# A change to a kernel

A Trainium2 kernel in raw Bass. Each change is traced through the code before it is run; then its result is given, and at the end why.

## The inputs

From the reference program:

~~~python
kernel_name = 'mk_adaln_ffn_d2_seqx_r8_da0e74'
~~~

The reference program's inputs, by name, type and shape:

~~~text
x: float32 [128, 32, 128]
fside_BxS_0: float32 [128, 32]
cond_1024: float32 [128, 128]
L0_ffn_gate_weight: float32 [8, 128]
L0_ffn_gate_bias: float32 [8]
L0_ffn_up_weights: float32 [8, 64, 128]
L0_ffn_down_weights: float32 [8, 128, 64]
L0_ffn_shared_up_weight: float32 [256, 128]
L0_ffn_shared_down_weight: float32 [128, 256]
L1_cond_Wz: float32 [256, 128]
L1_cond_bz: float32 [128]
L1_cond_Wr: float32 [256, 128]
L1_cond_br: float32 [128]
L1_cond_Wh: float32 [256, 128]
L1_cond_bh: float32 [128]
L1_cond_Wp: float32 [128, 128]
L1_cond_bp: float32 [128]
L1_ffn_ln1_w: float32 [128]
L1_ffn_ln1_b: float32 [128]
L1_ffn_w_qkv: float32 [128, 384]
L1_ffn_w_proj: float32 [128, 128]
L1_ffn_ln2_w: float32 [128]
L1_ffn_ln2_b: float32 [128]
L1_ffn_gate_w: float32 [128, 8]
L1_ffn_gate_b: float32 [8]
L1_ffn_w1: float32 [8, 128, 512]
L1_ffn_w2: float32 [8, 512, 128]
~~~

## The kernel

This version passes the check below. Parts that the changes do not touch are left out, as marked.

~~~python
import concourse.bass as bass
from concourse import mybir
from contextlib import ExitStack
F32 = mybir.dt.float32
BF16 = mybir.dt.bfloat16
I32 = mybir.dt.int32
ALU = mybir.AluOpType
ACT = mybir.ActivationFunctionType
AX = mybir.AxisListType
P = 128
B, N, D = 128, 32, 128
T = B * N
G = T // P
BG = P // N
MU, TOL, EPS, ITERS = 0.1, 1e-9, 1e-12, 31
class Memory:
    def __init__(self, nc, ctx):
        self.nc, self.ctx = nc, ctx
    def sb(self, name, shape, dt=F32):
        return self.ctx.enter_context(self.nc.sbuf_tensor(name, shape, dt))
    def ps(self, name, shape, dt=F32):
        return self.ctx.enter_context(self.nc.psum_tensor(name, shape, dt))
    def sem(self, name):
        return self.ctx.enter_context(self.nc.semaphore(name))
class Chain:
    def __init__(self, eng, sem, start=0):
        self.eng, self.sem, self.n = eng, sem, start
    def step(self, ins):
        ins.then_inc(self.sem, 1)
        self.n = self.n + 1
        self.eng.wait_ge(self.sem, self.n)
class Constants:
    def __init__(self, mem):
        self.ident = mem.sb("ident", [P, P])
        self.ones = mem.sb("ones", [P, P])
HALVES = 2
HG = G // HALVES
HBT = B // HALVES
TJ = 4
def sinkhorn(nc, io, consts, K, KT, u_last, v_last, early, x_n):
    ident, ones = consts.ident, consts.ones
    LOADS = 4
    GL, BL, W = G // LOADS, B // LOADS, T // LOADS
    TI = HG // TJ
    WIDE = 32
    with ExitStack() as ctx:
        mem = Memory(nc, ctx)
# ... lines 48 to 52 left out
        c_t = mem.sb("c_t", [P, B])
# ... lines 54 to 67 left out
        v_hist = mem.sb("v_hist", [P, ITERS + 1, B])
# ... lines 69 to 75 left out
        ps_t = [mem.ps(f"ps_vt{h}", [P, 512]) for h in range(HALVES)]
        ps_u = [mem.ps(f"ps_u{h}", [P, 512]) for h in range(HALVES)]
# ... lines 78 to 84 left out
        v_mm, v_den, t_mm, v_ready, u_mm, inv_done, u_ready, v_kept, u_kept = (
# ... lines 86 to 89 left out
        Kv = K[:].rearrange("p (g m) -> p g m", m=D)
# ... lines 91 to 94 left out
        with nc.Block() as block:
            @block.sync
            def _(sp):
                sp.dma_start(r_t[:], io["r_t"]).then_inc(s["cr_in"], 16)
                sp.dma_start(c_t[:], io["cond_t"]).then_inc(s["cr_in"], 16)
                for c in range(LOADS):
                    sp.dma_start(Kv[:, c * GL:(c + 1) * GL, :], xv[:, c * GL:(c + 1) * GL, :]).then_inc(x_in[c], 16)
                for c in range(LOADS):
                    sp.dma_start(KT[:, c * W:(c + 1) * W], io["x_t"][:, c * W:(c + 1) * W]).then_inc(xt_in[c], 16)
                sp.wait_ge(u_mm[1], 2)
                sp.dma_start(early.wx[:], io["gru_wx"].rearrange("(g p) d -> p g d", p=P)).then_inc(early.gru_in, 16)
                sp.dma_start(early.wh[:], io["gru_wh"].rearrange("(g p) d -> p g d", p=P)).then_inc(early.gru_in, 16)
                sp.dma_start(early.wp[:], io["gru_wp"]).then_inc(early.gru_in, 16)
                sp.dma_start(early.bias[:], io["gru_b"]).then_inc(early.gru_in, 16)
                sp.dma_start(early.h_in[:], io["cond_t"]).then_inc(early.gru_in, 16)
                sp.dma_start(early.up[:], io["up0_t"]).then_inc(early.ffn_in, 16)
                sp.dma_start(early.down[:], io["down0_t"].rearrange("(j p) d -> p j d", p=P)).then_inc(early.ffn_in, 16)
                sp.dma_start(x_n[:], io["x_nt"]).then_inc(early.ffn_in, 16)
                sp.dma_start(early.gate_w[:], io["gate_w0_t"]).then_inc(early.gate_in, 16)
                sp.dma_start(early.gate_b[:], io["gate_b0"].broadcast_to([P, 8])).then_inc(early.gate_in, 16)
            @block.gpsimd
            def _(pool):
# ... lines 117 to 140 left out
                with nc.gpsimd.Fori(0, ITERS) as i:
# ... lines 142 to 145 left out
                    for h in range(HALVES):
                        gs = slice(h * HG, (h + 1) * HG)
# ... lines 148 to 150 left out
            def _(act):
                fn = nc.scalar.activation
                for c in range(LOADS):
                    act.wait_ge(x_in[c], 16)
                    fn(K[:, c * W:(c + 1) * W], K[:, c * W:(c + 1) * W], ACT.Exp, scale=-1.0 / MU).then_inc(s["k_exp"], 1)
                for c in range(LOADS):
                    act.wait_ge(xt_in[c], 16)
                    fn(KT[:, c * W:(c + 1) * W], KT[:, c * W:(c + 1) * W], ACT.Exp, scale=-1.0 / MU).then_inc(s["kt_exp"], 1)
                act.wait_ge(s["made"], 15)
                for h in range(HALVES):
                    act.sem_inc(v_kept[h], 1)
                with nc.scalar.Fori(0, ITERS) as i:
                    act.wait_ge(s["diffed"], i + 1)
                    fn(over[:, 0, :], u_diff[:], ACT.Abs).then_inc(s["u_read"], 1)
                    act.wait_ge(s["u_read"], i + 2)
                    fn(over[:, 1, :], over[:, 0, :], ACT.Relu, bias=neg_tol[:],
                       accum_out=moved[:, bass.ds(i, 1)]).then_inc(s["judged"], 1)
                    act.wait_ge(s["judged"], i + 1)
                    for h in range(HALVES):
                        act.wait_ge(v_ready[h], i + 1)
                        nc.scalar.copy(v_hist[:, i + 1, h * HBT:(h + 1) * HBT], v_cur[:, h, :]).then_inc(v_kept[h], 1)
            @block.tensor
            def _(pe):
                mm = nc.tensor.matmul
# ... lines 175 to 209 left out
            def _(dve):
# ... lines 211 to 224 left out
                for h in range(HALVES):
                    gs = slice(h * HG, (h + 1) * HG)
# ... lines 227 to 230 left out
                tt(r_blk[:], r_t[:, :, None].broadcast_to([P, G, BG]),
                   own_batch[:, None, :].broadcast_to([P, G, BG]), ALU.mult).then_inc(s["dve"], 1)
# ... lines 233 to 236 left out
                def scale_by_c(n):
                    dve.wait_ge(s["kt_exp"], n + 1)
                    here = KTv[:, n * BL:(n + 1) * BL, :]
                    tt(here, here, c_t[:, n * BL:(n + 1) * BL, None].broadcast_to([P, BL, N]), ALU.mult).then_inc(s["kt_scaled"], 1)
# ... lines 241 to 243 left out
                def invert(h, i):
                    dve.wait_ge(t_mm[h], i + 1)
                    dve.wait_ge(v_kept[h], i + 1)
                    v.reciprocal(v_cur[:, h, :], ps_t[h][:, 0:HBT]).then_inc(v_ready[h], 1)
                def rows(h, i, c):
                    gs = slice(h * HG, (h + 1) * HG)
                    dve.wait_ge(u_mm[h], i + 1)
                    dve.wait_ge(u_kept[h], i + 1)
                    c.step(tt(den_u[:, h, :], rows_u[h][:, :, 0], least[:, gs], ALU.max))
                    v.reciprocal(inv_u[:, h, :], den_u[:, h, :]).then_inc(inv_done[h], 1)
                    dve.wait_ge(inv_done[h], i + 1)
                    tt(diagonal(h), inv_u[:, h, :].rearrange("p (j i) -> p j i", i=TI)[:, :, :, None].broadcast_to([P, TJ, TI, BG]),
                       r_blk[:, gs, :].rearrange("p (j i) b -> p j i b", i=TI), ALU.mult).then_inc(u_ready[h], 1)
# ... lines 257 to 275 left out
        with nc.Block() as block:
            @block.tensor
            def _(pe):
                nc.tensor.matmul(ps_s[0:1, 0:ITERS], ones[:, 0:1], moved[:], start=True, stop=True).then_inc(s["overs"], 1)
            @block.vector
            def _(dve):
                v = nc.vector
                c = Chain(dve, s["kdone"])
                dve.wait_ge(s["overs"], 1)
                c.step(v.tensor_scalar(still[:, 0, :], ps_s[0:1, 0:ITERS], 0.0, float(2 * ITERS), ALU.is_gt, ALU.mult))
                c.step(v.tensor_tensor(still[:, 1, :], still[:, 0, :], rounds[:], ALU.add))
# ... lines 287 to 294 stand in the diff
        self.wh = mem.sb("gru_wh", [P, 3, D])
        self.wp = mem.sb("gru_wp", [P, D])
        self.bias = mem.sb("gru_b", [P, 4])
        self.h_in = mem.sb("h_in", [P, B])
        self.up = mem.sb("up0", [P, 6 * P])
        self.down = mem.sb("down0", [P, 6, D])
        self.gate_w = mem.sb("gate_w0", [P, 8])
        self.gate_b = mem.sb("gate_b0", [P, 8])
        self.prefer = mem.sb("prefer0", [P, 8])
        self.gru_in = mem.sem("gru_in")
        self.ffn_in = mem.sem("ffn_in")
        self.gate_in = mem.sem("gate_in")
        self.pref = mem.sem("pref")
class LateWeights:
    COUNT = 6
    def __init__(self, mem):
# ... lines 311 to 316 left out
        self.gate_w = mem.sb("gate_w1", [P, 8])
        self.gate_b = mem.sb("gate_b1", [P, 8])
        self.ln1_wb = mem.sb("ln1_wb", [P, 2])
        self.ln2_wb = mem.sb("ln2_wb", [P, 2])
        self.loaded = mem.sem("late_in")
class Schedule:
    J, JR, STEPS = 6, 4, 4
# ... lines 324 to 366 stand in the diff
    E, GE = 8, 4
# ... lines 368 to 396 stand in the diff
        zh = mem.sb("zh", [P, B])
        kept = mem.sb("kept", [P, B])
        fresh = mem.sb("fresh", [P, B])
        ps_h = [mem.ps(f"ps_h{k}", [P, W]) for k in range(2)]
        ps_y = [mem.ps(f"ps_y{k}", [P, W]) for k in range(2)]
        ps_r = mem.ps("ps_gr", [P, 512])
# ... lines 403 to 420 stand in the diff
            mem.sem("g_" + n) for n in ("gates_mm", "c_mm", "p_mm", "r_done", "z_done", "c_done", "h_done", "rh_done",
                                        "y_done", "own"))
# ... lines 423 to 444 stand in the diff
                        sp.dma_start(w2[:], io["w2"]).then_inc(w_ready, 16)
                sp.dma_start(late.w_qkv[:].rearrange("p k d -> p (k d)"), io["w_qkv"]).then_inc(late.loaded, 16)
                sp.dma_start(late.w_proj[:, 0:D], io["w_proj"]).then_inc(late.loaded, 16)
                sp.dma_start(late.gate_w[:], io["gate_w1"]).then_inc(late.loaded, 16)
# ... lines 449 to 475 stand in the diff
                    j = ORDER[k]
                    if p >= 2:
                        pe.wait_ge(relu_done, S.relus[p - 2])
                    mm(ps_h[p % 2][:], up[:, j * P:(j + 1) * P], pt_n[:, q * W:(q + 1) * W], start=True, stop=True).then_inc(h_mm, 1)
                def output(p):
                    q, k = divmod(p, J)
                    if k == 0 and q >= 2:
                        pe.wait_ge(y_read, q - 1)
                    if p < S.UPS_FIRST and S.shared[p]:
# ... lines 485 to 491 stand in the diff
                            hidden(p)
                        else:
                            output(p)
                def from_x(t):
                    if t % STEPS == 0:
                        pe.wait_ge(y_read, t // STEPS + 1)
                    if t >= 1:
                        pe.wait_ge(z_done, t)
                    mm(ps_r[:, 0:B], wx[:, R, :], x1[:, :, t, :], start=True, stop=False)
# ... lines 501 to 524 stand in the diff
                    slots = S.slots[t]
                    if k == 0:
                        if q >= 1:
                            pe.wait_ge(h_done, q)
                        h = quarters(h_in)
                    else:
                        pe.wait_ge(y_done, t)
                        h = ys[:, :, t - 1, :]
                    mm(ps_r[:, 0:B], wh[:, R, :], h, start=False, stop=True).then_inc(gates_mm, 1)
                    mm(ps_z[:, 0:B], wh[:, Z, :], h, start=False, stop=True).then_inc(gates_mm, 1)
                    ffn(slots[:1])
                    pe.wait_ge(rh_done, t + 1)
                    mm(ps_c[t % 2][:, 0:B], wh[:, C, :], rh[:], start=False, stop=True).then_inc(c_mm, 1)
                    if t + 1 < N:
                        from_x(t + 1)
                    ffn(slots[1:2])
                    if k == STEPS - 1 and q < QS - 1:
                        pe.wait_ge(y_done, t + 1)
                        mm(ps_p[:, 0:B], wp[:], ys[:, :, t, :], start=True, stop=True).then_inc(p_mm, 1)
                    ffn(slots[2:])
            @block.scalar
# ... lines 546 to 583 stand in the diff
                    act.wait_ge(gates_mm, t * 2 + 1)
                    fn(gate[:, R, :], ps_r[:, 0:B], ACT.Sigmoid, bias=bias[:, R:R + 1]).then_inc(r_done, 1)
                    act.wait_ge(gates_mm, t * 2 + 2)
                    fn(gate[:, Z, :], ps_z[:, 0:B], ACT.Sigmoid, bias=bias[:, Z:Z + 1]).then_inc(z_done, 1)
                    act.wait_ge(c_mm, t + 1)
                    fn(gate[:, C, :], ps_c[t % 2][:, 0:B], ACT.Tanh, bias=bias[:, C:C + 1]).then_inc(c_done, 1)
                    ops = S.act_at[t]
                    if k == STEPS - 1 and q < QS - 1:
                        ffn(ops[:1])
                        act.wait_ge(p_mm, q + 1)
                        fn(h_in[:], ps_p[:, 0:B], ACT.Tanh, bias=bias[:, 3:4]).then_inc(h_done, 1)
                        ffn(ops[1:])
                    else:
                        ffn(ops)
            @block.vector
            def _(dve):
                v = nc.vector
# ... lines 601 to 679 stand in the diff
                    dve.wait_ge(r_done, t + 1)
                    if k == 0:
# ... lines 682 to 684 left out
                    else:
                        dve.wait_ge(y_done, t)
                        h = ys[:, :, t - 1, :]
                    tt(quarters(rh), quarters(gate[:, R, :]), h, ALU.mult).then_inc(rh_done, 1)
                    dve.wait_ge(z_done, t + 1)
                    c.step(tt(quarters(zh), quarters(gate[:, Z, :]), h, ALU.mult))
                    c.step(tt(quarters(kept), h, quarters(zh), ALU.subtract))
# ... lines 692 to 698 stand in the diff
class NormStats:
    def __init__(self, mem, name):
# ... lines 701 to 714 left out
        c.step(v.scalar_tensor_tensor(out=self.var[:], in0=self.var[:], scalar=1.0 / D, in1=self.a[:],
                                      op0=ALU.mult, op1=ALU.add))
# ... lines 717 to 722 left out
WIDE = D + 8
TC = 4
CHUNKS = N // TC
def norm_first(nc, io, consts, ys, x1, xn_t, rows, late):
    ident = consts.ident
    with ExitStack() as ctx:
        mem = Memory(nc, ctx)
        st = NormStats(mem, "ln1")
        wb = late.ln1_wb
# ... lines 732 to 735 left out
        ps_x = [mem.ps(f"ps_x{k}", [P, TC * B]) for k in range(2)]
        y_mm, y_out, r_mm, r_out, stats, own, act_own, rooted, xh_done, x_mm, x_out, gate_in, g_mm, g_out = (
            mem.sem("a_" + n) for n in ("y_mm", "y_out", "r_mm", "r_out", "stats", "own", "act_own", "rooted", "xh_done", "x_mm", "x_out",
                                        "gate_in", "g_mm", "g_out"))
        def batches(t, g):
            return t[:, :, :, g].rearrange("p q n -> p (q n)")
        with nc.Block() as block:
            @block.tensor
            def _(pe):
                mm = nc.tensor.matmul
                pe.wait_ge(gate_in, 1)
                mm(ps_g[:, 0:8], consts.ones[:], late.gate_scaled[:], start=True, stop=True).then_inc(g_mm, 1)
                pe.wait_ge(gate_in, 2)
                for c in range(CHUNKS):
                    if c >= 2:
                        pe.wait_ge(y_out, c - 1)
                    for k in range(TC):
                        at = (k % 2) * WIDE
# ... lines 754 to 756 left out
                for c in range(CHUNKS):
# ... lines 758 to 761 left out
                    for k in range(TC):
                        at = (k % 2) * D
# ... lines 764 to 777 left out
            def _(act):
# ... lines 779 to 808 left out
            def _(dve):
# ... lines 810 to 831 left out
E_MOE, HID = 8, 4 * D
# ... lines 833 to 835 left out
SLOTS = E_MOE * CAP
# ... lines 837 to 853 left out
        self.first = [sum(self.SIZES[:n]) for n in range(len(self.SIZES))]
        self.last = [f + k - 1 for f, k in zip(self.first, self.SIZES)]
def attend_and_route(nc, io, consts, xn_t, rows, late, tables, sorted_x):
    ident, ones = consts.ident, consts.ones
    E = E_MOE
    CB = 8
    NC = B // CB
    GR = CB // BG
    J, R, DK = 4, 4, 8
    DE = DK + 1
# ... lines 864 to 866 left out
    S = RouteGroups()
    GROUPS = len(S.SIZES)
    PAIR = 2 * S.SIZES[0]
    IDLE = S.IDLE
    w_qkv, w_proj, gate_b = late.w_qkv, late.w_proj, late.gate_b
    with ExitStack() as ctx:
        mem = Memory(nc, ctx)
# ... lines 874 to 877 left out
        warm = mem.sb("warm", [P, 1])
# ... lines 879 to 886 left out
        on = mem.sb("on", [P, 2, CT])
# ... lines 888 to 895 left out
        prefer = mem.sb("prefer1", [P, E])
        before = mem.sb("before", [P, P], BF16)
# ... lines 898 to 905 left out
        logits = mem.sb("logits1", [P, G, E])
        gate_bias = mem.sb("gate_bias", [P, E])
        top = mem.sb("top1", [P, G])
        eq = mem.sb("eq1", [P, G, E])
        hot = mem.sb("hot1", [P, PAIR, E], BF16)
        slot = mem.sb("slot1", [P, G])
        count = mem.sb("count1", [P, E])
# ... lines 913 to 927 left out
        ps_t = mem.ps("ps_pt", [P, J * P])
# ... lines 929 to 944 left out
        with nc.Block() as block:
            @block.gpsimd
            def _(pool):
# ... lines 948 to 1024 left out
            def _(sp):
                sp.wait_ge(made, FILL - 1)
                sp.dma_start(sorted_x.rearrange("(e s) w -> s e w", s=CAP)[0:P],
                             tables.nobody[:, None, :].broadcast_to([P, E, ROW])).then_inc(tables.filled, 16)
            @block.tensor
            def _(pe):
                mm = nc.tensor.matmul
# ... lines 1032 to 1049 left out
                def scores(c):
# ... lines 1051 to 1074 left out
                def mix(c, k):
                    pe.wait_ge(t_out, c * 2 + 2)
                    pe.wait_ge(v_out, c + 1)
                    for g in range(GR):
                        for j in range(J):
                            for q in range(BG):
                                at = (g * J + j) * R * DE
# ... lines 1082 to 1180 left out
                def output(c):
                    act.wait_ge(ot_mm, c + 1)
                    if c >= 2:
                        act.wait_ge(p_mm, c - 1)
                    nc.scalar.copy(o_t[:, c % 2, :], ps_ot).then_inc(ot_out, 1)
# ... lines 1186 to 1343 left out
def experts(nc, io, consts, late, tables, w1, w2, w_ready, sorted_x):
    ident = consts.ident
    ln2_wb = late.ln2_wb
    E = E_MOE
# ... lines 1348 to 1352 left out
        mem = Memory(nc, ctx)
# ... lines 1354 to 1362 left out
        ps_h = [mem.ps(f"m_h{k}", [P, HID]) for k in range(2)]
        ps_y = [mem.ps(f"m_y{k}", [P, 512]) for k in range(2)]
        loaded = [mem.sem(f"m_loaded{k}") for k in range(BUFS)]
        stored = [mem.sem(f"m_stored{k}") for k in range(BUFS)]
        xh_out, x_mm, x_out, w_near, h_mm, h_out, y_mm, r_out, y_out = (
            mem.sem("m_" + n) for n in ("xh_out", "x_mm", "x_out", "w_near", "h_mm", "h_out", "y_mm", "r_out", "y_out"))
# ... lines 1369 to 1372 left out
            def _(sp):
                sp.wait_ge(tables.sent, 16 * N)
                sp.wait_ge(tables.filled, 16)
                for d in range(TILES):
                    k = d % BUFS
                    at = sp.value_load(tables.base_i[0:1, d:d + 1], min_val=0, max_val=SLOTS - P)
                    if d >= BUFS:
                        sp.wait_ge(stored[k], 16 * (d // BUFS))
                    sp.dma_start(xt[:, k, :], sorted_x[bass.ds(at, P), :]).then_inc(loaded[k], 16)
            @block.gpsimd
            def _(pool):
                for d in range(TILES):
                    k = d % BUFS
                    pool.wait_ge(y_out, d + 1)
                    pool.wait_ge(r_out, 2 * d + 2)
                    nc.gpsimd.indirect_dma_start(out, bass.IndirectOffsetOnAxis(ap=token_i[:, d:d + 1], axis=0),
                                                 yb[:, k, :], None, bounds_check=T - 1, oob_is_err=False).then_inc(stored[k], 16)
                for k in range(BUFS):
                    pool.wait_ge(stored[k], 16 * ((TILES - 1 - k) // BUFS + 1))
# ... lines 1392 to 1495 left out
        buf_a = keep.sb("buf_a", [P, T])
# ... lines 1497 to 1500 left out
        u_last = keep.sb("u_last", [P, G])
        v_last = keep.sb("v_last", [P, B])
        early, late = EarlyWeights(keep), LateWeights(keep)
# ... lines 1504 to 1509 left out
        ys = buf_a[:].rearrange("p (q n g) -> p q n g", q=BG, n=N)
# ... lines 1511 to 1556 left out
~~~

## The check

Each version is built for the chip and then run in the instruction-level simulator with its race detector on. The run must end, and the outputs must be finite and agree with the reference within bounds. A version can fail by a data race, a semaphore race, a deadlock, NaN or inf, wrong values, a read of memory that it has not written, or a refusal by the build. The simulator fills memory that was never written with NaN and refuses most reads of bytes that still belong to an earlier tile.

## Change 1, to the kernel above

~~~diff
--- before.py
+++ after.py
@@ -287,8 +287,8 @@
                 c.step(v.tensor_reduce(stop[:], still[:, 1, :], AX.X, ALU.min))
                 c.step(v.tensor_scalar(stop_i[:], stop[:], float(ITERS), None, ALU.min))
                 k = v.value_load(stop_i[0:1, 0:1], min_val=0, max_val=ITERS)
+                c.step(v.tensor_copy(v_last[:], v_hist[:, k, :]))
                 c.step(v.tensor_tensor(u_last[:], u_hist[:, k + 1, :], kinv[:], ALU.mult))
-                c.step(v.tensor_tensor(v_last[:], v_hist[:, k, :], c_t[:], ALU.mult))
 class EarlyWeights:
     def __init__(self, mem):
         self.wx = mem.sb("gru_wx", [P, 3, D])
@@ -324,43 +324,52 @@
     ORDER = (4, 5, 0, 1, 2, 3)
     QS = N // STEPS
     PAIRS = QS * J
-    UPS_FIRST = 12
-    DOWNS_FIRST = 8
-    ACT_CAP = 3
+    UPS_FIRST = 24
+    LEAD_DOWNS = (0, 1, 6, 7, 2, 3, 4, 5)
     RELUS = 3
+    NEXT = 2
     def __init__(self):
-        ups = [("up", p) for p in range(self.UPS_FIRST, self.PAIRS)]
-        downs = [("down", p) for p in range(self.DOWNS_FIRST, self.PAIRS)]
-        left = []
-        for k in range(max(len(ups), len(downs))):
-            left += ups[k:k + 1] + downs[k:k + 1]
-        self.slots = [left[3 * t:3 * t + 3] for t in range(N)]
-        self.shared = [self.ORDER[p % self.J] >= self.JR for p in range(self.PAIRS)]
+        J, STEPS = self.J, self.STEPS
+        self.shared = [self.ORDER[p % J] >= self.JR for p in range(self.PAIRS)]
+        ups = list(range(self.UPS_FIRST, self.PAIRS))
+        downs = [p for p in range(self.PAIRS) if p not in self.LEAD_DOWNS]
+        self.slots = []
+        for t in range(N):
+            here = []
+            for s in range(3 if t % 2 else 2):
+                behind = (t + 1) // STEPS + 1
+                due = [p for p in downs if p // J <= behind]
+                if ups and (s == 0 or not due):
+                    here.append(("up", ups.pop(0)))
+                elif due:
+                    here.append(("down", downs.pop(0)))
+            self.slots.append(here)
+        assert not ups and not downs
         self.act_at = [[] for _ in range(N)]
-        self.gate_at = [[] for _ in range(N + 1)]
+        self.gate_at = [[] for _ in range(N)]
         self.add_at = [[] for _ in range(N)]
-        waiting, carried = [], []
+        self.late = []
         for t in range(N):
-            fresh = carried
-            carried = []
-            for k, (what, p) in enumerate(self.slots[t]):
-                if what == "up":
-                    (fresh if k == 0 else carried).append(p)
-                elif p % self.J == self.J - 1:
-                    self.add_at[t].append(p // self.J)
-            waiting += [("relu", p) for p in fresh] + [("square", p) for p in fresh if not self.shared[p]]
-            self.act_at[t], waiting = waiting[:self.ACT_CAP], waiting[self.ACT_CAP:]
-            self.gate_at[t if t >= N - 2 * self.STEPS else t + 1] += [p for what, p in self.act_at[t] if what == ("relu" if self.shared[p] else "square")]
-        assert not waiting and not carried
+            for s, (what, p) in enumerate(self.slots[t]):
+                at = t if s == 0 else t + 1
+                if what == "up" and self.shared[p]:
+                    self.act_at[at].append(("relu", p))
+                    self.gate_at[at + 1].append(p)
+                elif what == "up":
+                    self.act_at[at] += [("relu", p), ("square", p)]
+                elif not self.shared[p]:
+                    (self.gate_at[t - self.NEXT] if t >= self.NEXT else self.late).append(p)
+                if what == "down" and p % J == J - 1:
+                    self.add_at[t].append(p // J)
         lead = list(range(self.UPS_FIRST))
-        late = [p for p in lead if not self.shared[p]]
-        self.relus = self.count([lead] + [[p for what, p in ops if what == "relu"] for ops in self.act_at])
-        self.squares = self.count([lead] + [[p for what, p in ops if what == "square"] for ops in self.act_at])
-        self.late = late[self.JR:self.JR + 2]
-        self.late_at = [late[self.JR + 2 + k:self.JR + 3 + k] for k in range(N)]
-        self.gates = self.count([late[:self.JR + 2]] + [x + y for x, y in zip(self.late_at, self.gate_at)])
-    def count(self, groups):
-        order = [p for group in groups for p in group]
+        self.relu_order = lead + [p for ops in self.act_at for what, p in ops if what == "relu"]
+        self.relus = self.count(self.relu_order)
+        self.squares = self.count(lead + [p for ops in self.act_at for what, p in ops if what == "square"])
+        first = [p for p in self.LEAD_DOWNS if not self.shared[p]]
+        self.gates = self.count(first + self.late + [p for group in self.gate_at for p in group])
+        self.last_gate = [max(self.gates[p] for p in range(q * J, q * J + J) if not self.shared[p]) for q in range(self.QS)]
+        self.ys = self.count(list(self.LEAD_DOWNS) + [p for group in self.slots for what, p in group if what == "down"])
+    def count(self, order):
         return {p: k + 1 for k, p in enumerate(order)}
 def plan_ffn_gru(nc, io, consts, K, KT, u_last, v_last, pt_n, x_n, x1, ys, early, late, w1, w2, w_ready):
     ident = consts.ident
@@ -368,29 +377,33 @@
     CH = 4
     W = 512
     CB = CH * BG
+    CHS = G // CH
+    PARTS = 2
+    TP = N // PARTS
     Z, R, C = range(3)
     S = Schedule()
-    J, JR, STEPS, QS, PAIRS, ORDER = S.J, S.JR, S.STEPS, S.QS, S.PAIRS, S.ORDER
-    SLOTS_H = S.UPS_FIRST + 2
+    J, JR, STEPS, QS, ORDER = S.J, S.JR, S.STEPS, S.QS, S.ORDER
+    SLOTS_H = S.UPS_FIRST
     wx, wh, wp, bias, h_in, up, down = early.wx, early.wh, early.wp, early.bias, early.h_in, early.up, early.down
     gate_w, gate_b, prefer = early.gate_w, early.gate_b, early.prefer
     cw_d = nc.dram_tensor("cw_d", (E, T), F32, kind="Internal").ap()
     with ExitStack() as ctx:
         mem = Memory(nc, ctx)
-        scores = mem.sb("scores", [P, G, E])
-        biased = mem.sb("biased", [P, G, E])
-        pair_hi = mem.sb("pair_hi", [P, 2 * G, 2])
-        pair_lo = mem.sb("pair_lo", [P, 2 * G, 2])
-        best = mem.sb("best", [P, 2 * G])
-        second = mem.sb("second", [P, 2 * G])
-        third = mem.sb("third", [P, 2 * G])
-        gmask = mem.sb("gmask", [P, G, 2])
-        eq = mem.sb("eq", [P, G, E])
-        top = mem.sb("top", [P, G])
-        hot = mem.sb("hot", [P, 2, G, E])
-        cw = mem.sb("cw", [P, G, E])
+        scores = mem.sb("scores", [P, N, E])
+        biased = mem.sb("biased", [P, TP, E])
+        pair_hi = mem.sb("pair_hi", [P, 2 * TP, 2])
+        pair_lo = mem.sb("pair_lo", [P, 2 * TP, 2])
+        best = mem.sb("best", [P, 2 * TP])
+        second = mem.sb("second", [P, 2 * TP])
+        third = mem.sb("third", [P, 2 * TP])
+        gmask = mem.sb("gmask", [P, TP, 2])
+        eq = mem.sb("eq", [P, TP, E])
+        top = mem.sb("top", [P, TP])
+        hot = mem.sb("hot", [P, 2, TP, E])
+        cw = mem.sb("cw", [P, N, E])
+        warm = mem.sb("warm0", [P, 8])
         relu = mem.sb("relu", [P, S.RELUS, W])
-        act2 = mem.sb("act2", [P, SLOTS_H, W])
+        act2 = mem.sb("act2", [P, SLOTS_H - T // W, W])
         cw_b = mem.sb("cw_b", [P, 2, JR, W])
         gate = mem.sb("gate", [P, 3, B])
         rh = mem.sb("rh", [P, B])
@@ -403,18 +416,20 @@
         ps_z = mem.ps("ps_gz", [P, 512])
         ps_c = [mem.ps(f"ps_gc{k}", [P, 512]) for k in range(2)]
         ps_p = ps_c[1]
-        ps_t = ps_c
-        ps_l = ps_r[:, 0:G * E].rearrange("p (g e) -> p g e", e=E)
-        ps_w = (ps_z, ps_c[0], ps_c[1])
+        ps_u = ps_c
+        ps_l = [t[:, 0:TP * E].rearrange("p (n e) -> p n e", e=E) for t in (ps_z, ps_r)]
+        ps_w = (ps_c[0], ps_c[1], ps_z)
         cw_t = K[0:E, :]
-        cw_nb = cw_t.rearrange("e (n b) -> e n b", b=B)
         pt_nb = pt_n[:].rearrange("p (n b) -> p n b", b=B)
-        scaled, t_mm, pt_ready, turned, l_mm, scored, dve_s, weighed, w_mm, w_even, w_odd, w_out, w_back0, w_back1 = (
-            mem.sem("p_" + n) for n in ("scaled", "t_mm", "pt_ready", "turned", "l_mm", "scored", "dve", "weighed", "w_mm",
-                                        "w_even", "w_odd", "w_out", "w_back0", "w_back1"))
+        timed, u_mm, pt_ready, l_mm, scored, dve_s, weighed, w_mm, w_first, w_second, w_out, w_back0, w_back1 = (
+            mem.sem("p_" + n) for n in ("timed", "u_mm", "pt_ready", "l_mm", "scored", "dve", "weighed", "w_mm",
+                                        "w_first", "w_second", "w_out", "w_back0", "w_back1"))
         w_back = (w_back0, w_back1)
         def quarters(t):
             return t[:].rearrange("p (q g) -> p q g", q=BG)
+        def held(p):
+            k = p % SLOTS_H
+            return KT[:, k * W:(k + 1) * W] if k < T // W else act2[:, k - T // W, :]
         h_mm, y_mm, relu_done, squared, gated, y_read = (
             mem.sem("f_" + n) for n in ("h_mm", "y_mm", "relu_done", "squared", "gated", "y_read"))
         gates_mm, c_mm, p_mm, r_done, z_done, c_done, h_done, rh_done, y_done, own = (
@@ -423,22 +438,25 @@
         with nc.Block() as block:
             @block.sync
             def _(sp):
-                sp.wait_ge(w_even, G // CH // 2)
-                sp.wait_ge(w_odd, G // CH // 2)
                 def repeat(q):
                     tok = slice(q * W, (q + 1) * W)
                     for half in range(2):
                         sp.dma_start(cw_b[half * 64:half * 64 + 64, q % 2],
                                      cw_d[:, tok].rearrange("(j h) w -> h j w", h=2)[half][None].broadcast_to([64, JR, W])
                                      ).then_inc(w_back[q % 2], 16)
+                sp.wait_ge(w_first, 1)
                 sp.dma_start(cw_d[:, 0:W], cw_t[:, 0:W]).then_inc(w_out, 16)
                 sp.wait_ge(w_out, 16)
                 repeat(0)
-                sp.dma_start(cw_d[:, W:T], cw_t[:, W:T]).then_inc(w_out, 16)
+                sp.wait_ge(w_first, 4)
+                sp.dma_start(cw_d[:, W:4 * W], cw_t[:, W:4 * W]).then_inc(w_out, 16)
                 sp.wait_ge(w_out, 32)
-                for q in range(1, QS):
-                    if q >= 2:
-                        sp.wait_ge(gated, S.gates[(q - 1) * J - 1])
+                repeat(1)
+                sp.wait_ge(w_second, 4)
+                sp.dma_start(cw_d[:, 4 * W:T], cw_t[:, 4 * W:T]).then_inc(w_out, 16)
+                sp.wait_ge(w_out, 48)
+                for q in range(2, QS):
+                    sp.wait_ge(gated, S.last_gate[q - 2])
                     repeat(q)
                     if q == 3:
                         sp.dma_start(w1[:], io["w1"]).then_inc(w_ready, 16)
@@ -449,27 +467,35 @@
                 sp.dma_start(late.gate_b[:], io["gate_b1"].broadcast_to([P, 8])).then_inc(late.loaded, 16)
                 sp.dma_start(late.ln1_wb[:], io["ln1_wb"]).then_inc(late.loaded, 16)
                 sp.dma_start(late.ln2_wb[:], io["ln2_wb"]).then_inc(late.loaded, 16)
+            @block.gpsimd
+            def _(pool):
+                for c in range(CHS):
+                    here = KT[:, c * W:(c + 1) * W].rearrange("p (b n) -> p b n", n=N)
+                    nc.gpsimd.tensor_tensor(here, here, v_last[:, c * CB:(c + 1) * CB, None].broadcast_to([P, CB, N]),
+                                            ALU.mult).then_inc(timed, 1)
             @block.tensor
             def _(pe):
                 mm = nc.tensor.matmul
-                def turn_plan(c):
-                    pe.wait_ge(scaled, c + 1)
+                def spread_u(c):
                     if c >= 2:
                         pe.wait_ge(pt_ready, c - 1)
-                    for gg in range(c * CH, (c + 1) * CH):
-                        last = nc.tensor.transpose(ps_t[c % 2][:, (gg - c * CH) * P:(gg - c * CH + 1) * P],
-                                                   K[:, gg * P:(gg + 1) * P], ident[:])
-                    last.then_inc(t_mm, 1)
-                def logits(c):
-                    pe.wait_ge(pt_ready, c + 1)
-                    for gg in range(c * CH, (c + 1) * CH):
-                        last = mm(ps_l[:, gg, :], KT[:, gg * P:(gg + 1) * P], gate_w[:], start=True, stop=True)
+                    for k in range(CH):
+                        g = c * CH + k
+                        last = nc.tensor.transpose(ps_u[c % 2][:, k * P:(k + 1) * P], u_last[:, g:g + 1].broadcast_to([P, P]), ident[:])
+                    last.then_inc(u_mm, 1)
+                def logits(q):
+                    part, first = divmod(q * STEPS, TP)
+                    for k in range(STEPS):
+                        n = q * STEPS + k
+                        last = mm(ps_l[part][:, first + k, :], pt_n[:, n * B:(n + 1) * B], gate_w[:], start=True, stop=True)
                     last.then_inc(l_mm, 1)
-                def turn_weights(c):
-                    if c >= 3:
-                        pe.wait_ge(w_odd if c % 2 == 0 else w_even, (c - 3) // 2 + 1)
-                    for g in range(CH):
-                        last = nc.tensor.transpose(ps_w[c % 3][0:E, g * P:(g + 1) * P], cw[:, c * CH + g, :], ident[:])
+                def turn_weights(q):
+                    if q >= 3 and q < 7:
+                        pe.wait_ge(w_first, q - 2)
+                    if q == 7:
+                        pe.wait_ge(w_second, 1)
+                    for k in range(STEPS):
+                        last = nc.tensor.transpose(ps_w[q % 3][0:E, k * B:(k + 1) * B], cw[:, q * STEPS + k, :], ident[:])
                     last.then_inc(w_mm, 1)
                 def hidden(p):
                     q, k = divmod(p, J)
@@ -485,7 +511,7 @@
                         pe.wait_ge(squared, S.squares[p])
                     else:
                         pe.wait_ge(gated, S.gates[p])
-                    mm(ps_y[q % 2][:], down[:, ORDER[k], :], act2[:, p % SLOTS_H, :], start=k == 0, stop=k == J - 1).then_inc(y_mm, 1)
+                    mm(ps_y[q % 2][:], down[:, ORDER[k], :], held(p), start=k == 0, stop=k == J - 1).then_inc(y_mm, 1)
                 def ffn(slots):
                     for what, p in slots:
                         if what == "up":
@@ -501,24 +527,35 @@
                     mm(ps_z[:, 0:B], wx[:, Z, :], x1[:, :, t, :], start=True, stop=False)
                     mm(ps_c[t % 2][:, 0:B], wx[:, C, :], x1[:, :, t, :], start=True, stop=False)
                 pe.wait_ge(early.gate_in, 32)
-                for c in range(G // CH):
-                    turn_plan(c)
-                    if c >= 1:
-                        logits(c - 1)
-                logits(G // CH - 1)
+                for c in range(CHS):
+                    spread_u(c)
                 pe.wait_ge(early.ffn_in, 48)
-                pe.wait_ge(turned, G // CH)
-                for p in range(S.UPS_FIRST):
-                    hidden(p)
-                for p in (0, 1):
-                    output(p)
+                pe.wait_ge(pt_ready, CHS)
+                for q in range(QS):
+                    logits(q)
+                    hidden(q)
+                hidden(QS)
+                hidden(QS + 1)
                 pe.wait_ge(weighed, 1)
                 pe.wait_ge(scored, 1)
-                for c in range(G // CH):
-                    turn_weights(c)
-                for p in range(2, S.DOWNS_FIRST):
+                for q in range(QS // 2):
+                    turn_weights(q)
+                for p in range(QS + 2, 16):
+                    hidden(p)
+                for p in S.LEAD_DOWNS[:4]:
                     output(p)
+                pe.wait_ge(weighed, 2)
+                for q in range(QS // 2, QS):
+                    turn_weights(q)
+                for p in range(16, 20):
+                    hidden(p)
+                for p in S.LEAD_DOWNS[4:]:
+                    output(p)
+                for p in range(20, S.UPS_FIRST):
+                    hidden(p)
                 pe.wait_ge(early.gru_in, 80)
+                pe.wait_ge(w_second, 4)
+                pe.wait_ge(scored, 2)
                 from_x(0)
                 for t in range(N):
                     q, k = divmod(t, STEPS)
@@ -546,38 +583,44 @@
             def _(act):
                 fn = nc.scalar.activation
                 def rectify(p):
+                    n = S.relus[p]
                     act.wait_ge(h_mm, p + 1)
-                    if p >= S.RELUS:
-                        before = p - S.RELUS
-                        if before in S.squares:
-                            act.wait_ge(squared, S.squares[before])
+                    if n > S.RELUS:
+                        taken = S.relu_order[n - S.RELUS - 1]
+                        if taken in S.squares:
+                            act.wait_ge(squared, S.squares[taken])
                         else:
-                            act.wait_ge(gated, S.gates[before])
-                    fn(relu[:, p % S.RELUS, :], ps_h[p % 2][:], ACT.Relu).then_inc(relu_done, 1)
+                            act.wait_ge(gated, S.gates[taken])
+                    fn(relu[:, n % S.RELUS, :], ps_h[p % 2][:], ACT.Relu).then_inc(relu_done, 1)
                 def square(p):
-                    act.wait_ge(relu_done, S.relus[p])
+                    n = S.relus[p]
+                    act.wait_ge(relu_done, n)
                     if p >= SLOTS_H:
-                        act.wait_ge(y_mm, p - SLOTS_H + 1)
-                    fn(act2[:, p % SLOTS_H, :], relu[:, p % S.RELUS, :], ACT.Square).then_inc(squared, 1)
+                        act.wait_ge(y_mm, S.ys[p - SLOTS_H])
+                    fn(held(p), relu[:, n % S.RELUS, :], ACT.Square).then_inc(squared, 1)
                 def ffn(ops):
                     for what, p in ops:
                         if what == "relu":
                             rectify(p)
                         else:
                             square(p)
-                for c in range(G // CH):
-                    act.wait_ge(pt_ready, c + 1)
-                    nc.scalar.copy(pt_nb[:, :, c * CB:(c + 1) * CB].rearrange("p n b -> p b n"),
-                                   KT[:, c * CH * P:(c + 1) * CH * P].rearrange("p (b n) -> p b n", n=N)).then_inc(turned, 1)
-                act.wait_ge(l_mm, G // CH)
-                fn(scores[:], ps_l, ACT.Sigmoid).then_inc(scored, 1)
-                for p in range(S.UPS_FIRST):
+                act.wait_ge(early.gate_in, 32)
+                fn(warm[:], gate_b[:], ACT.Sigmoid)
+                for p in range(QS + 2):
                     rectify(p)
                     square(p)
-                for c in range(0, G // CH, 2):
-                    act.wait_ge(w_mm, c + 1)
-                    nc.scalar.copy(cw_nb[:, :, c * CB:(c + 1) * CB],
-                                   ps_w[c % 3][0:E, :].rearrange("e (b n) -> e n b", n=N)).then_inc(w_even, 1)
+                    if p == 4:
+                        act.wait_ge(l_mm, QS // 2)
+                        fn(scores[:, 0:TP, :], ps_l[0], ACT.Sigmoid).then_inc(scored, 1)
+                    if p == QS:
+                        act.wait_ge(l_mm, QS)
+                        fn(scores[:, TP:N, :], ps_l[1], ACT.Sigmoid).then_inc(scored, 1)
+                for q in range(QS // 2):
+                    act.wait_ge(w_mm, q + 1)
+                    nc.scalar.copy(cw_t[:, q * W:(q + 1) * W], ps_w[q % 3][0:E, :]).then_inc(w_first, 1)
+                for p in range(QS + 2, S.UPS_FIRST):
+                    rectify(p)
+                    square(p)
                 act.wait_ge(early.gru_in, 80)
                 for t in range(N):
                     q, k = divmod(t, STEPS)
@@ -601,79 +644,80 @@
                 tt = v.tensor_tensor
                 def gating(p):
                     q, k = divmod(p, J)
-                    here = act2[:, p % SLOTS_H, :]
                     if S.shared[p]:
                         dve.wait_ge(relu_done, S.relus[p])
                         if p >= SLOTS_H:
-                            dve.wait_ge(y_mm, p - SLOTS_H + 1)
-                        r = relu[:, p % S.RELUS, :]
-                        tt(here, r, r, ALU.mult).then_inc(gated, 1)
+                            dve.wait_ge(y_mm, S.ys[p - SLOTS_H])
+                        r = relu[:, S.relus[p] % S.RELUS, :]
+                        tt(held(p), r, r, ALU.mult).then_inc(gated, 1)
                     else:
                         dve.wait_ge(squared, S.squares[p])
                         dve.wait_ge(w_back[q % 2], 32 * (q // 2) + 32)
-                        tt(here, here, cw_b[:, q % 2, ORDER[k], :], ALU.mult).then_inc(gated, 1)
+                        tt(held(p), held(p), cw_b[:, q % 2, ORDER[k], :], ALU.mult).then_inc(gated, 1)
                 def add(q):
-                    dve.wait_ge(y_mm, (q + 1) * J)
+                    dve.wait_ge(y_mm, S.ys[q * J + J - 1])
                     tt(x1[:, :, q * STEPS:(q + 1) * STEPS, :].rearrange("p q n g -> p n q g"),
                        ps_y[q % 2][:].rearrange("p (n q g) -> p n q g", q=BG, n=STEPS),
                        x_n[:, q * W:(q + 1) * W].rearrange("p (n q g) -> p n q g", q=BG, n=STEPS), ALU.add).then_inc(y_read, 1)
-                Kv = K[:].rearrange("p (g m) -> p g m", m=D)
-                for c in range(G // CH + 1):
-                    if c < G // CH:
-                        tt(Kv[:, c * CH:(c + 1) * CH, :], Kv[:, c * CH:(c + 1) * CH, :],
-                           u_last[:, c * CH:(c + 1) * CH, None].broadcast_to([P, CH, D]), ALU.mult).then_inc(scaled, 1)
-                    if c >= 1:
-                        b = c - 1
-                        dve.wait_ge(t_mm, b + 1)
-                        tt(KT[:, b * W:(b + 1) * W].rearrange("p (b n) -> p b n", n=N),
-                           ps_t[b % 2][:].rearrange("p (b n) -> p b n", n=N),
-                           v_last[:, b * CB:(b + 1) * CB, None].broadcast_to([P, CB, N]), ALU.mult).then_inc(pt_ready, 1)
+                for c in range(CHS):
+                    dve.wait_ge(u_mm, c + 1)
+                    dve.wait_ge(timed, c + 1)
+                    tt(pt_nb[:, :, c * CB:(c + 1) * CB].rearrange("p n b -> p b n"),
+                       ps_u[c % 2][:].rearrange("p (b n) -> p b n", n=N),
+                       KT[:, c * W:(c + 1) * W].rearrange("p (b n) -> p b n", n=N), ALU.mult).then_inc(pt_ready, 1)
                 c = Chain(dve, dve_s)
+                def weigh(part):
+                    ns = slice(part * TP, (part + 1) * TP)
+                    wide = [P, TP, E]
+                    dve.wait_ge(scored, part + 1)
+                    c.step(tt(biased[:], scores[:, ns, :], gate_b[:, None, :].broadcast_to(wide), ALU.add))
+                    quad = biased[:].rearrange("p g (q h w) -> p (g q) h w", q=2, w=2)
+                    c.step(tt(pair_hi[:], quad[:, :, :, 0], quad[:, :, :, 1], ALU.max))
+                    c.step(tt(pair_lo[:], quad[:, :, :, 0], quad[:, :, :, 1], ALU.min))
+                    c.step(tt(best[:], pair_hi[:, :, 0], pair_hi[:, :, 1], ALU.max))
+                    c.step(tt(second[:], pair_hi[:, :, 0], pair_hi[:, :, 1], ALU.min))
+                    c.step(tt(third[:], pair_lo[:, :, 0], pair_lo[:, :, 1], ALU.max))
+                    c.step(tt(second[:], second[:], third[:], ALU.max))
+                    c.step(tt(best[:], best[:], second[:], ALU.add))
+                    gs = best[:].rearrange("p (g q) -> p g q", q=2)
+                    c.step(tt(gmask[:, :, 0], gs[:, :, 0], gs[:, :, 1], ALU.is_ge))
+                    c.step(tt(gmask[:, :, 1], gs[:, :, 0], gs[:, :, 1], ALU.is_lt))
+                    c.step(tt(biased[:].rearrange("p g (q w) -> p (g q) w", q=2),
+                              biased[:].rearrange("p g (q w) -> p (g q) w", q=2),
+                              gmask[:].rearrange("p g q -> p (g q)")[:, :, None].broadcast_to([P, 2 * TP, GE]), ALU.mult))
+                    for n in range(2):
+                        c.step(v.tensor_reduce(top[:], biased[:], AX.X, ALU.max))
+                        c.step(tt(eq[:], biased[:], top[:, :, None].broadcast_to(wide), ALU.is_equal))
+                        c.step(tt(eq[:], eq[:], prefer[:, None, :].broadcast_to(wide), ALU.mult))
+                        c.step(v.tensor_reduce(top[:], eq[:], AX.X, ALU.max))
+                        c.step(tt(hot[:, n], eq[:], top[:, :, None].broadcast_to(wide), ALU.is_equal))
+                        if n == 0:
+                            c.step(v.scalar_tensor_tensor(out=biased[:], in0=hot[:, 0], scalar=-1e30, in1=biased[:],
+                                                          op0=ALU.mult, op1=ALU.add))
+                    c.step(tt(hot[:, 0], hot[:, 0], hot[:, 1], ALU.add))
+                    c.step(tt(cw[:, ns, :], hot[:, 0], scores[:, ns, :], ALU.mult))
+                    c.step(v.tensor_reduce(top[:], cw[:, ns, :], AX.X, ALU.add))
+                    c.step(v.tensor_scalar(top[:], top[:], 1e-20, None, ALU.add))
+                    c.step(v.reciprocal(top[:], top[:]))
+                    v.scalar_tensor_tensor(out=cw[:, ns, :], in0=cw[:, ns, :], scalar=2.5, in1=top[:, :, None].broadcast_to(wide),
+                                           op0=ALU.mult, op1=ALU.mult).then_inc(weighed, 1)
+                    dve.wait_ge(weighed, part + 1)
                 dve.wait_ge(early.pref, 1)
                 dve.wait_ge(early.gate_in, 32)
-                dve.wait_ge(scored, 1)
-                c.step(tt(biased[:], scores[:], gate_b[:, None, :].broadcast_to([P, G, E]), ALU.add))
-                quad = biased[:].rearrange("p g (q h w) -> p (g q) h w", q=2, w=2)
-                c.step(tt(pair_hi[:], quad[:, :, :, 0], quad[:, :, :, 1], ALU.max))
-                c.step(tt(pair_lo[:], quad[:, :, :, 0], quad[:, :, :, 1], ALU.min))
-                c.step(tt(best[:], pair_hi[:, :, 0], pair_hi[:, :, 1], ALU.max))
-                c.step(tt(second[:], pair_hi[:, :, 0], pair_hi[:, :, 1], ALU.min))
-                c.step(tt(third[:], pair_lo[:, :, 0], pair_lo[:, :, 1], ALU.max))
-                c.step(tt(second[:], second[:], third[:], ALU.max))
-                c.step(tt(best[:], best[:], second[:], ALU.add))
-                gs = best[:].rearrange("p (g q) -> p g q", q=2)
-                c.step(tt(gmask[:, :, 0], gs[:, :, 0], gs[:, :, 1], ALU.is_ge))
-                c.step(tt(gmask[:, :, 1], gs[:, :, 0], gs[:, :, 1], ALU.is_lt))
-                c.step(tt(biased[:].rearrange("p g (q w) -> p (g q) w", q=2),
-                          biased[:].rearrange("p g (q w) -> p (g q) w", q=2),
-                          gmask[:].rearrange("p g q -> p (g q)")[:, :, None].broadcast_to([P, 2 * G, GE]), ALU.mult))
-                for n in range(2):
-                    c.step(v.tensor_reduce(top[:], biased[:], AX.X, ALU.max))
-                    c.step(tt(eq[:], biased[:], top[:, :, None].broadcast_to([P, G, E]), ALU.is_equal))
-                    c.step(tt(eq[:], eq[:], prefer[:, None, :].broadcast_to([P, G, E]), ALU.mult))
-                    c.step(v.tensor_reduce(top[:], eq[:], AX.X, ALU.max))
-                    c.step(tt(hot[:, n], eq[:], top[:, :, None].broadcast_to([P, G, E]), ALU.is_equal))
-                    if n == 0:
-                        c.step(v.scalar_tensor_tensor(out=biased[:], in0=hot[:, 0], scalar=-1e30, in1=biased[:],
-                                                      op0=ALU.mult, op1=ALU.add))
-                c.step(tt(hot[:, 0], hot[:, 0], hot[:, 1], ALU.add))
-                c.step(tt(cw[:], hot[:, 0], scores[:], ALU.mult))
-                c.step(v.tensor_reduce(top[:], cw[:], AX.X, ALU.add))
-                c.step(v.tensor_scalar(top[:], top[:], 1e-20, None, ALU.add))
-                c.step(v.reciprocal(top[:], top[:]))
-                v.scalar_tensor_tensor(out=cw[:], in0=cw[:], scalar=2.5, in1=top[:, :, None].broadcast_to([P, G, E]),
-                                       op0=ALU.mult, op1=ALU.mult).then_inc(weighed, 1)
-                for b in range(1, G // CH, 2):
-                    dve.wait_ge(w_mm, b + 1)
-                    v.tensor_copy(cw_nb[:, :, b * CB:(b + 1) * CB],
-                                  ps_w[b % 3][0:E, :].rearrange("e (b n) -> e n b", n=N)).then_inc(w_odd, 1)
+                for part in range(PARTS):
+                    weigh(part)
+                for q in range(QS // 2, QS):
+                    dve.wait_ge(w_mm, q + 1)
+                    v.tensor_copy(cw_t[:, q * W:(q + 1) * W], ps_w[q % 3][0:E, :]).then_inc(w_second, 1)
                 dve.wait_ge(early.ffn_in, 48)
-                for p in range(2, J):
-                    gating(p)
+                for p in S.LEAD_DOWNS:
+                    if not S.shared[p]:
+                        gating(p)
                 add(0)
                 for p in S.late:
                     gating(p)
                 dve.wait_ge(early.gru_in, 80)
+                dve.wait_ge(w_out, 48)
                 c = Chain(dve, own)
                 for t in range(N):
                     q, k = divmod(t, STEPS)
@@ -692,7 +736,7 @@
                     dve.wait_ge(c_done, t + 1)
                     c.step(tt(fresh[:], gate[:, Z, :], gate[:, C, :], ALU.mult))
                     tt(ys[:, :, t, :], quarters(kept), quarters(fresh), ALU.add).then_inc(y_done, 1)
-                    for p in S.late_at[t] + S.gate_at[t]:
+                    for p in S.gate_at[t]:
                         gating(p)
                     for n in S.add_at[t]:
                         add(n)
~~~

### Trace

1. Hunks in order.
- Sinkhorn tail: `v_last` becomes a copy of `v_hist[:, k, :]`, without `c_t`.
- `Schedule`: 24 leading ups, `LEAD_DOWNS`, new `slots`, `act_at`, `gate_at`, `late`, `relu_order`, `last_gate`, `ys`.
- Allocations: router tiles halve, `warm0` is new, `act2` has 16 slots, and `held(p)` uses KT for 8 more. `ps_u`, `ps_l` and `ps_w` are remapped over `ps_c`, `ps_z` and `ps_r`.
- SP: three stores to `cw_d`, and `repeat` gated by `last_gate`.
- Pool: new in-place multiply of KT, semaphore `timed`.
- PE: `spread_u`, `logits` by time step, new lead order, added waits.
- ACT: new slot rule, sigmoid in two parts, copies into `cw_t`.
- DVE: the product into `pt_nb`, `weigh(part)`, `add` through `S.ys`, and a `w_out` wait.

2. Does the missing `c_t` change the plan? `scale_by_c` multiplies KT by `c_t` in place, and `invert` stores the plain reciprocal. The old path used K·u·(v·c); the new one uses (KT·c)·v·u. `diagonal(h)` is applied from rows without another factor, and `kinv` still corrects `u_hist`. The lines that build `kinv` are left out, but the printed data flow agrees with K and KT being the same kernel. The factor appears once either way.

3. Layout. `u_last[:, g:g+1].broadcast_to([P, P])` transposed gives out[j, p] = u[p, g]. Four groups fill 512 fp32, one bank. KT columns are b·32+n; chunk c holds 16 batches, matching `v_last[:, c*CB:(c+1)*CB]`. The output goes to `pt_nb` at n·128+b. `logits` takes columns n·128 onward, so partition is b; `turn_weights` returns n·128+b in `cw_t`. The orders agree. Pool touches only SBUF, so the operand is legal.

4. Can ACT overwrite KT while DVE or Pool still uses it? For p = 0, `held(0)` is KT[0:512]. `rectify(0)` waits `h_mm` 1, and PE waits `pt_ready` 8 before the first `hidden`. Each `pt_ready` follows DVE's read, which waited on `timed`. All eight KT chunks are finished by then. KT's possible aliases in the outer function lie in unprinted lines; no printed line puts `x1` or `w1` there.

5. Does bank sharing collide?
- `ps_u`: chunk c ≥ 2 waits `pt_ready` c−1, the right reader of that bank.
- `ps_l[0]` is `ps_z`, written by logits 0..3 and read after `l_mm` 4. `turn_weights(2)` rewrites it after `scored` 1.
- `ps_l[1]` is `ps_r`, rewritten by `from_x(0)` after `scored` 2.
- `ps_w`: q=3 waits `w_first` 1, q=4 waits 2, q=5 waits 3, q=6 waits 4, q=7 waits `w_second` 1. The previous owners are 0, 1, 2, 3 and 4.
- `from_x(0)` additionally waits `w_second` 4.

The Trainium skill's PSUM page says `first_mm` clears written bits over a bank, not data; logits and transposes are single-shot, so nothing is lost. Output groups for q=0 and q=1 interleave, but in `ps_y[0]` and `ps_y[1]`.

6. Schedule by hand. Up 24+t stands first at t = 0..23. Downs: t=0 [8], t=1 [9,10], t=2 [11], t=3 [12,13], t=10 [23], t=11 [24,25], t=22 [41], t=23 [42,43], t=24 [44,45], t=25 [46,47]. Both lists empty, so the assert holds. `late` is [8,9,10]; `gate_at[0]` = [11], `gate_at[1]` = [24], `gate_at[2]` = [25,14], `gate_at[22]` = [44,45], `gate_at[23]` = [46,47]. Index `at + 1` peaks at 20, for shared up 43 at t=19.

7. Lead phase deadlock? ACT's sigmoid at p=4 waits `l_mm` 4, issued before `hidden(3)`. At p=8 it waits 8, issued before `hidden(7)`. PE issues hidden 8 and 9 before waiting `weighed` 1, so ACT reaches both. `turn_weights(3)` needs ACT's copy of q=0, which follows p=9. DVE then reaches weigh(1), and `w_mm` 5 unblocks `w_second` 1. Downs 0,1,6,7 need `squared`; downs 2..5 need gates 1..4, which need `w_back0` 32 from SP after `w_first` 1. `add(0)` waits `ys[5]` = 8. Every wait has an earlier supplier.

8. Loop phase. `from_x(4)` on PE at t=3 waits `y_read` 2; `add(1)` is at DVE t=2, after down 11 at PE t=2. `from_x(24)` at t=23 waits 7; down 41 is at t=22. `from_x(28)` at t=27 waits 8; down 47 is at t=25. Bank reuse: down 12 at t=3 waits `y_read` 1, down 42 at t=23 waits 6, supplied by add(5) at t=18. Up 47 at t=23 is relu'd and squared on ACT at t=23; its relu precedes `p_mm`, and DVE's gate follows `y_done` 24. No cycle closes.

9. Slot reuse. `relu_order` is 0..47, so n = p+1; n=4 takes index 0, the holder of the same slot modulo 3. Up 27 waits `gates[24]`, issued at DVE t=1, while ACT asks at t=3. `held(24)` reuses slot 0 after `ys[0]` = 1; `held(26)` waits `ys[2]` = 5; `held(47)` waits down 23 from t=10. Counts follow issue order on each engine.

10. DMA counts. Each `repeat` adds 32. For q=2 the gate wait is 64, and `repeat(2)` begins after `last_gate[0]` = 4, so the old waits and reads are over. For q=3, `last_gate[1]` = 8, reached at t=0. For q=7, gate 35 at t=16 frees the buffer needed at t=22. The DMA page's warning about two DMAs sharing a semaphore is met: every `w_out` store is waited for (16, 32, 48), and both halves of a repeat are required together. Stores touch columns disjoint from concurrent repeat reads. DVE waits `w_out` 48 before writing `ys`, covering a possible overlap with `cw_t`.

11. `weigh`: parts share `biased`, `top`, `hot`; the final operation of part 0 is waited through `weighed` 1. Tiles are [P,16,8], quads [P,32,2,2], shapes agree. Memory: `act2` grows 4096 bytes, `warm0` 32, router tiles shrink 3136, a net 992 bytes. `warm0` reads `gate_b` after `early.gate_in` 32 and is never read.

12. Nothing traced breaks. The riskiest new access is ACT writing `held(p)` into KT, closed by `pe.wait_ge(pt_ready, CHS)` ahead of `hidden(0)`. The remaining doubt is aliasing in unprinted lines. The forecast is a pass.

Verdict before the run: it passes the check (chance of passing: 82 in 100).

### Result

The version passed the check. It also gave the right result on a Trainium2 chip.

## Why change 1 passed

A near version failed with a data race:

~~~text
RaceCondition: Single-core race (core 0)
WRITE(buf_a) without proper synchronization with prior op READ(buf_a) that updates p_w_out to 48, but this WRITE only waited on p_w_out >= 32. The prior op is SDMA packets on HWDGE queue of SP (qSPDynamicHW) engines 0,1,2,3,4,5,6,7 (#26 on engine 0).
Prior Instruction I-586 :  SP DMACopy wait:S[p_w_second]>=4 out=[dt.float32@cw_d_set+2048:[[4096, 8], [1, 2048]]] in=[dt.float32@buf_a_set+2048:[[4096, 8], [1, 2048]]] queue=qSPDynamicHW mode=Copy oob_is_err=True cce_op=AluOpType.bypass single_packet=False ant_dge_precooked=True  update:S[p_w_out]+=16
[cut]
~~~

From that version to this one:

~~~diff
--- before.py
+++ after.py
@@ -718,4 +718,5 @@
                     gating(p)
                 dve.wait_ge(early.gru_in, 80)
+                dve.wait_ge(w_out, 48)
                 c = Chain(dve, own)
                 for t in range(N):
~~~

The easiest place to break is the first recurrent output. `ys` is a view of `buf_a`, and the message shows that the third `cw_d` store also reads `buf_a`. That store's source is `cw_t[:, 4 * W:T]`, offset 2048 with 2048 columns. The printed code makes `cw_t` a view of `K`; the line tying `K` to `buf_a` is left out, but the message supplies the link.

SP issues this store after `w_second` 4. DVE's `tt(ys[:, :, t, :], ...)` (likely the WRITE, since the message names only the buffer) must not start before the read ends. Without the added line, DVE knows only `w_out` 32: its late gatings wait on `w_back`, and `repeat(1)` is issued after `sp.wait_ge(w_out, 32)`. The near run says exactly this: the WRITE "only waited on p_w_out >= 32" while the read brings it to 48.

The passing version adds `dve.wait_ge(w_out, 48)` before the time loop. The three stores add 16 each and each is waited for in turn, so 48 means the last read is over. The deciding rule is the message's: an engine's write must be ordered after the completion of a prior DMA read of the same bytes, here shown by `w_out` at 48. The DMA page agrees that only the full increment means completion. What the near version gives on a chip is not run.

The trace in hindsight. Step 10 decided it: "DVE waits `w_out` 48 before writing `ys`, covering a possible overlap with `cw_t`". The near run turns "possible" into real. Step 12 nevertheless ranked the KT write by ACT as riskiest.

Step 9 is right that "n=4 takes index 0": this is the index into `relu_order`, since `taken = S.relu_order[n - S.RELUS - 1]`. Its entry is p=0 with n=1, and n=1 and n=4 share slot 1 of `relu[:, n % S.RELUS, :]`. Step 1 is too broad where it says "router tiles halve": `scores` and `cw` keep their size, because G and N are both 32, and the 3136 bytes of step 11 rightly leave them out.

The counts recompute correctly, among them `late` [8,9,10], gate waits 64, and 992 bytes net.

Step 2 rested on left-out lines for the dropped `c_t`, and step 4 on unprinted aliases of KT. The pass settles both for the checked run: values were right and no race was reported.

To carry over. When a change splits a DMA store out of a buffer and issues one part later, check that the next engine write over the bytes that the last part reads, through any view of that buffer, waits for the semaphore total of the last part or for something that implies it, not only for the total implied by earlier parts.
